# A change to a kernel

A Trainium2 kernel in raw Bass. Each change is traced through the code before it is run; then its result is given, and at the end why.

## The kernel

This version passes the check below. Parts that the changes do not touch are left out, as marked.

~~~python
from contextlib import ExitStack
import numpy as np
import concourse.bass as bass
from concourse import mybir
ALU = mybir.AluOpType
ACT = mybir.ActivationFunctionType
F32 = mybir.dt.float32
F32R = mybir.dt.float32r
BF16 = mybir.dt.bfloat16
U32 = mybir.dt.uint32
I32 = mybir.dt.int32
AX = mybir.AxisListType
P = 128
BATCH, SEQ = 16, 256
PAIR = 2
TOK = PAIR * SEQ
TILES = TOK // P
PASSES = BATCH // PAIR
HEADS, HD = 16, 8
GROUPS, QUAD = 4, 32
HPG = HEADS // GROUPS
V1 = HD + 1
V2 = 2 * V1
EXPERTS = 8
# ... lines 25 to 27 left out
MQH, MQD = 4, 32
MV1 = MQD + 1
BANKS = 4
SLOTS = 64
NEG = -1.0e30
RANK, QGROUP = 32, 16
LIN_EPS = 1e-5
CLIP = float(np.float32(1.0) - np.float32(1e-7))
# ... lines 36 to 47 stand in the diff
    "moe0": [("router", EXPERTS), ("rbias", EXPERTS), ("w1", EXPERTS * FF0), ("b1", EXPERTS * CH0),
             ("w2", EXPERTS * FF0), ("b2", P)],
# ... lines 50 to 59 left out
ONCE = ("masks", "lora")
LOADS = {"const": ("const",), "masks": ("masks",), "first": ("causal0",), "moe0": ("moe0",), "front": ("causal1", "mqa", "moe1"),
         "lora": ("lora",), "back": ("qlora", "linear"), "late": ("causal2", "mlp", "arccos")}
def columns():
    out, at = {}, 0
    for stage, parts in STAGES.items():
        first, names = at, {}
# ... lines 67 to 78 left out
    def __init__(self, sem, counts, ahead=0):
        self.sem, self.base, self.total, self.ahead = sem, {}, 0, ahead
# ... lines 81 to 83 left out
    def at(self, turn, stage, n=1):
        return turn.count(self.total, self.ahead + self.base[stage] + n)
# ... lines 86 to 89 left out
CAUSAL = ("causal0", "causal1", "causal2")
HEADED_STAGES = ("causal0", "causal1", "linear", "causal2")
ATTENTION = HEADED_STAGES + ("mqa", "arccos")
NORMS = {
# ... lines 94 to 107 left out
TWICE = ("mqa", "causal2")
# ... lines 109 to 113 left out
ESETS = PAIR * HPG
TRIOS = (3, 3, 2)
CSETS = GROUPS * len(TRIOS)
HEADW = SEQ + P
QSETS = PAIR * 2
WROWS = 2 * EXPERTS
UNITS = PAIR * 2
UHEADS = HEADS // 2
ARC_STEPS = 6
FSETS = EXPERTS * 2
REGION = 62688
# ... lines 125 to 132 left out
def weave(runs, halves):
    if runs:
        for half in halves:
# ... lines 136 to 139 left out
    for half in halves:
        for _ in half:
            pass
# ... lines 143 to 149 stand in the diff
class Region:
    def __init__(self, nc, ctx, name, size):
        self.nc, self.ctx, self.name, self.size = nc, ctx, name, size
        ctx.enter_context(nc.sbuf_tensor(f"{name}_region", [P, size // 4], F32))
        self.base = nc.sbuf_base - size
        self.v18 = ctx.enter_context(nc.sbuf_tensor(f"{name}_v18", [P, TILES, HEADS, V2], F32))
        self.ps = ctx.enter_context(nc.psum_tensor(f"{name}_ps", [P, BANKS, 512], F32))
# ... lines 157 to 162 left out
class Half:
    def __init__(self, region, name, parts, passes):
        nc = region.nc
        stages = {n for _, n in parts} | {"load"}
        self.front, self.region, self.passes = parts is FRONT, region, passes
# ... lines 168 to 176 left out
        def rounded(buf, shape, first=0):
            return nc.alloc_sbuf_tensor_at(f"{name}_{buf}", shape, F32R, offset=region.base + used[1] + 4 * first)
        used = [0, 0]
        def signal(sig, counts, ahead=0):
            mine = {s: n for s, n in counts.items() if s in stages}
            if not mine:
                return None
            slot = ALIKE.get(sig, sig)
            out = Signal(region.sem(slot), mine, region.spent.get(slot, ahead))
            region.spent[slot] = out.ahead + passes * out.total
            return out
        self.ps = region.ps
        self.x = sb("x", [P, TOK])
        self.z = sb("z", [P, TOK])
        self.xn = sb("xn", [P, TOK])
# ... lines 192 to 196 left out
        self.q4r, self.k4r = qkr[:, 0:GROUPS, :], qkr[:, GROUPS:, :]
        self.wbc = self.qk
        self.v18 = region.v18
        self.v9 = self.v18[:, :, :, 0:V1]
        if self.front:
# ... lines 202 to 204 left out
            scratch = sb("scratch", [P, 7 * TOK])
# ... lines 206 to 209 left out
        else:
            self.vs = sb("vs", [P, 2, UHEADS, V1])
            self.nsum = sb("nsum", [P, 2, UHEADS])
            scratch = sb("cosines", [P, 2 * 2 * UHEADS * SEQ])
# ... lines 214 to 221 left out
        self.parts["arccos"] = [] if self.front else [self.y[:], self.z[:], self.sq[:], self.cen[:]]
        self.recip = {s: scratch[:, 0:TOK] for s in HEADED_STAGES}
# ... lines 224 to 230 stand in the diff
            self.back_to_tok = self.qk[:, 4:8, :].rearrange("p a c -> p (a c)")
            self.slot_of = self.split_parts[:, :].rearrange("p (n c) -> p n c", c=SLOTS)
# ... lines 233 to 249 left out
        self.norm_sq = signal("norm_sq", {n: 1 for n in norms})
        self.norm_var = signal("norm_var", {n: 1 for n in norms})
# ... lines 252 to 266 stand in the diff
        self.max_pair = signal("max_pair", {s: 1 for s in CAUSAL + ("mqa",)})
# ... lines 268 to 277 stand in the diff
        self.den_ln = signal("den_ln", {s: 1 for s in HEADED_STAGES + ("arccos",)})
        self.rden_ready = signal("rden_ready", {s: 1 for s in HEADED_STAGES + ("arccos",)})
        self.den_step = signal("den_step", {"mqa": 2 * PAIR})
        self.y_ready = signal("y_ready", {"mqa": PAIR})
# ... lines 282 to 289 left out
        self.gap_ready = signal("gap_ready", {"moe1": 1})
        self.gap_exp = signal("gap_exp", {"moe1": 1})
# ... lines 292 to 302 left out
        self.wT_ps = signal("wT_ps", {"moe1": 1})
# ... lines 304 to 313 left out
        self.arc_raw = signal("arc_raw", {"arccos": 2})
        self.arc_sq = signal("arc_sq", {"arccos": 2})
        self.arc_norm_ps = signal("arc_norm_ps", {"arccos": 2})
# ... lines 317 to 330 left out
def build(nc, x_dram, w_dram, qw_dram, out_dram):
    cols, width = columns()
    with ExitStack() as ctx:
        def sb(name, shape, dt=F32):
            return ctx.enter_context(nc.sbuf_tensor(name, shape, dt))
        def sem(name):
            return ctx.enter_context(nc.semaphore(name))
        skip = cols["const"][0]
# ... lines 339 to 345 stand in the diff
        weff_int = nc.alloc_sbuf_tensor_at("weff_int", [P, 6 * P], I32, offset=nc.sbuf_base - 4 * 6 * P)
        ident_bf, mask_q, before_bf = (sb(n, [P, P], BF16) for n in ("ident_bf", "mask_q", "before_bf"))
# ... lines 348 to 351 left out
        handed = [sb(f"handed{i}", [P, TOK]) for i in range(2)]
        one, two = Region(nc, ctx, "one", REGION), Region(nc, ctx, "two", REGION)
# ... lines 354 to 360 stand in the diff
            if stage in ONCE:
                return once_at(stage)[:, at - cols[stage][0]:at - cols[stage][0] + n]
            return wts[:, at - skip:at - skip + n]
        def C(name):
            return W("const", name)
# ... lines 366 to 376 left out
        def weights_of(s):
            return loaded[group[s]], 16 * len(LOADS[group[s]])
# ... lines 379 to 381 left out
        def centre_bank(n):
            return 3 if n in TWICE else 0
        def norm_pe(pe, h, turn, n):
            src, _, centred, _, _, gain = NORMS[n]
# ... lines 386 to 397 left out
        def norm_act(act, h, turn, n):
            src, _, centred, eps, _, _ = NORMS[n]
# ... lines 400 to 425 left out
        def norm_dve(dve, h, turn, n):
            src, dst, centred, _, _, gain = NORMS[n]
# ... lines 428 to 452 left out
        def take_over_dve(dve, h, turn):
# ... lines 454 to 464 left out
            dve.wait_ge(h.resid.sem, h.resid.at(turn, "load"))
            nc.vector.tensor_copy(handed[0][:], handed[1][:]).then_inc(moved, 1)
        def rows(j, n):
            return slice(QUAD * j, QUAD * j + n)
        def values_pe(h, bank, w, n):
            for t in range(TILES):
                last = nc.tensor.matmul(h.ps[:, bank, t * n:(t + 1) * n], h.xn[:, t * P:(t + 1) * P], w,
                                        start=True, stop=True)
            last.then_inc(h.v_ps.sem, 1)
        def headed_project_pe(pe, h, turn, s):
# ... lines 475 to 538 stand in the diff
            return (b, 0, P, 0, GROUPS, js) if part == 0 else (b, 1, SEQ, 2 * (part - 1), 2, js)
        def max_pe(pe, h, turn, s):
            for m in range(MSETS):
                yield
                b, qt, keys, g0, ng, js = mset(m)
                if m == 0:
                    yield
                    pe.wait_ge(h.q_ready.sem, h.q_ready.at(turn, s, 2))
                    pe.wait_ge(h.k_ready.sem, h.k_ready.at(turn, s, 2))
                    pe.wait_ge(h.v_ready.sem, h.v_ready.at(turn, s))
# ... lines 549 to 573 left out
        def max_dve(dve, h, turn, s):
            for m in range(MSETS):
                yield
                b, qt, keys, g0, ng, js = mset(m)
# ... lines 578 to 582 left out
                into = max_columns(h, slice(2 * b + qt, 2 * b + qt + 1), 0)[:, 0, js, g0:g0 + ng]
# ... lines 584 to 595 left out
        def trio(e):
            g, i = e // len(TRIOS), e % len(TRIOS)
            first = sum(TRIOS[:i])
            return g, [(n // HPG, n % HPG) for n in range(first, first + TRIOS[i])]
        def causal_scores_pe(pe, h, turn, s):
            for e in range(CSETS + 1):
                yield
                if e < CSETS:
                    g, heads = trio(e)
# ... lines 605 to 624 left out
                    last.then_inc(h.score_ps.sem, 1)
                if e > 0:
                    yield from causal_pv_pe(pe, h, turn, s, e - 1)
        def causal_pv_pe(pe, h, turn, s, e):
            g, heads = trio(e)
            yield
            pe.wait_ge(h.probs_ready.sem, h.probs_ready.at(turn, s, e + 1))
            if e % len(TRIOS) == 0:
                if g > 0:
                    pe.wait_ge(h.part_ready.sem, h.part_ready.at(turn, s, g))
# ... lines 635 to 638 left out
            for k, (b, j) in enumerate(heads):
                last = nc.tensor.matmul(h.ps[rows(j, V2), 3, b * SEQ + P:(b + 1) * SEQ], h.v18[:, 2 * b + 1, GROUPS * j + g, :],
# ... lines 641 to 699 stand in the diff
                n = TRIOS[e % len(TRIOS)]
                if e % len(TRIOS) == 1 and e > 1:
# ... lines 702 to 704 left out
                act.wait_ge(h.score_ps.sem, h.score_ps.at(turn, s, e + 1))
                if e >= 2:
                    act.wait_ge(h.pv_ps.sem, h.pv_ps.at(turn, s, e - 1))
                nc.scalar.activation(h.probs[:, e % 2, 0:n * HEADW].rearrange("p (k c) -> p k c", c=HEADW),
                                     h.ps[:, 0:n, 0:HEADW], ACT.Exp, scale=float(HD) ** -0.5).then_inc(h.probs_ready.sem, 1)
        def causal_parts_dve(dve, h, turn, s):
# ... lines 711 to 745 stand in the diff
        def heads_out_pe(pe, h, turn, s):
            yield
            pe.wait_ge(h.part_ready.sem, h.part_ready.at(turn, s, UNITS if s == "arccos" else HPG))
            for bank, pick, done in ((1, "den", h.den_ps), (0, "dense", h.yT_ps)):
                for j in range(HPG):
                    if s == "arccos":
# ... lines 752 to 758 stand in the diff
            nc.tensor.matmul(h.ps[:, 1, :], W(s, "o"), h.xn[:], start=True, stop=True).then_inc(h.o_ps.sem, 1)
        def heads_out_act(act, h, turn, s):
# ... lines 761 to 765 left out
            if s == "linear":
                nc.scalar.activation(recip, h.ps[:, 1, :], ACT.Ln, bias=C("lin_eps")).then_inc(h.den_ln.sem, 1)
# ... lines 768 to 796 left out
        def headed_act(act, h, turn, s):
            yield from headed_project_act(act, h, turn, s)
            if s in CAUSAL:
# ... lines 800 to 806 stand in the diff
        def headed_dve(dve, h, turn, s):
# ... lines 808 to 816 left out
        def mqa_norm_dve(dve, h, turn, s, b):
            heads, dims = MQH, MQD
            yield
            dve.wait_ge(h.pv_ps.sem, h.pv_ps.at(turn, s, QSETS // PAIR * (b + 1)))
            o = h.ps[:, 3, 0:2 * heads * (dims + 1)].rearrange("p (h d) -> p h d", d=dims + 1)
            r = h.rden[:, b, :].unsqueeze(2)
            nc.vector.tensor_copy(r, o[:, :, dims:]).then_inc(h.den_step.sem, 1)
# ... lines 824 to 844 left out
        def mqa_pe(pe, h, turn, s):
# ... lines 846 to 872 left out
            for e in range(QSETS + 1):
# ... lines 874 to 891 left out
                if e > 0:
# ... lines 893 to 897 left out
                    for i in range(2):
                        for qt in range(2):
                            c = (qt * MQH + 2 * jp + i) * MV1
                            for kt in range(2):
                                w = (i * 2 + kt) * SEQ + qt * P
                                last = nc.tensor.matmul(h.ps[:, 3, c:c + MV1], h.probs[:, (e - 1) % 2, w:w + P],
                                                        h.v33[:, 2 * b + kt, :], start=(kt == 0), stop=(kt == 1),
                                                        skip_group_check=True)
# ... lines 906 to 955 left out
                nc.tensor.matmul(h.ps[:, bank, :], C("blk8"), square[:], start=True, stop=True).then_inc(h.arc_norm_ps.sem, 1)
# ... lines 957 to 995 left out
        def arccos_pv_pe(pe, h, turn, s, u):
# ... lines 997 to 1007 left out
            last.then_inc(h.pv_ps.sem, 1)
        def arccos_act(act, h, turn, s):
            yield
            for i, (bias, ps_sig, raw, square) in enumerate((("bq", h.q_ps, h.y, h.sq), ("bk", h.k_ps, h.z, h.cen))):
                yield
                act.wait_ge(ps_sig.sem, ps_sig.at(turn, s))
                nc.scalar.activation(raw[:], h.ps[:, i, :], ACT.Identity, bias=W(s, bias)).then_inc(h.arc_raw.sem, 1)
                yield
                act.wait_ge(h.arc_raw.sem, h.arc_raw.at(turn, s, i + 1))
                nc.scalar.activation(square[:], raw[:], ACT.Square).then_inc(h.arc_sq.sem, 1)
            yield
            for i, rn in enumerate((h.sq, h.xn)):
# ... lines 1020 to 1022 left out
                nc.scalar.activation(rn[:], rn[:], ACT.Ln, scale=float(2 ** 20)).then_inc(h.arc_ln.sem, 1)
                yield
# ... lines 1025 to 1031 stand in the diff
                    yield
                    act.wait_ge(h.head_ps.sem, h.head_ps.at(turn, s, 2 * i + c + 1))
# ... lines 1034 to 1036 left out
            for u in range(UNITS):
                cosines = h.cosines[:, u % 2, :]
                for n, (func, scale, bias, in_table) in enumerate(steps):
# ... lines 1040 to 1047 left out
                    else:
                        nc.scalar.activation(cosines, cosines, func, scale=scale, bias=C(bias)).then_inc(h.arc_pass.sem, 1)
# ... lines 1050 to 1500 left out
                pe.wait_ge(h.norm_out.sem, h.norm_out.at(turn, "qlora"))
# ... lines 1502 to 1518 left out
                                 bias=W("qlora", "beta")[:, i:i + 1]).then_inc(h.gelu_ready.sem, 1)
        def block_dve(dve, h, turn, s):
# ... lines 1521 to 1528 left out
            out, done = (h.z, h.resid) if i < 2 else (h.y, h.lin_sum)
# ... lines 1530 to 1536 left out
        def table(name):
# ... lines 1538 to 1540 left out
        def run(eng, runs, stage_of, before_back=None):
            def half(h, parts, turn):
# ... lines 1543 to 1553 left out
        def _(sp):
            def load(s):
                first, end, _ = cols[s]
                into = once_at(s) if s in ONCE else wts[:, first - skip:end - skip]
                sp.dma_start(into, w_dram[:, first:end]).then_inc(loaded[group[s]], 16)
            def load_x(p, tokens):
                if not isinstance(p, Turn):
                    p = Turn(None, p)
                sp.wait_ge(one_front.resid.sem, one_front.resid.at(p, "load"))
# ... lines 1563 to 1572 left out
            for s in ("causal0", "moe0", "causal1", "mqa", "moe1"):
                load(s)
# ... lines 1575 to 1585 stand in the diff
                store(two_back, Turn(i, 0), bass.ds(i * TOK, TOK))
            for p in range(PASSES - 3, PASSES - 1):
# ... lines 1588 to 1591 left out
        def _(pool):
            for h in (one_front, two_front):
                nc.gpsimd.memset(h.v18[:], 1.0).then_inc(consts_ready, 1)
                nc.gpsimd.memset(h.negm[:], 0.0).then_inc(consts_ready, 1)
# ... lines 1596 to 1602 stand in the diff
                last = nc.tensor.matmul(two_back.ps[:, i // 4, i % 4 * P:(i % 4 + 1) * P],
                                        W("lora", "la")[0:RANK, i * P:(i + 1) * P],
# ... lines 1605 to 1611 stand in the diff
            pe.wait_ge(consts_ready, CONSTS)
            run(pe, PE_RUNS, {"norm": norm_pe, "causal": headed_pe, "linear": headed_pe, "mqa": mqa_pe, "moe0": moe0_pe,
                     "moe1": moe1_pe, "mlp": mlp_pe, "arccos": arccos_pe, "block": block_pe}, lora_pe)
        @block.scalar
        def _(act):
            act.wait_ge(loaded["const"], 16)
            act.wait_ge(consts_ready, CONSTS)
            run(act, ACT_RUNS, {"norm": norm_act, "causal": headed_act, "linear": headed_act, "mqa": mqa_act, "moe0": moe0_act,
                      "moe1": moe1_act, "mlp": mlp_act, "arccos": arccos_act, "block": block_act})
        def dequant_dve(dve):
# ... lines 1622 to 1624 left out
            nc.vector.tensor_scalar(weff[:], weff[:], 1.0 / 7.5, -1.0, ALU.mult, ALU.add).then_inc(dequant_step, 1)
            dve.wait_ge(dequant_step, 2)
            dve.wait_ge(loaded["lora"], 16)
            nc.vector.tensor_tensor(weff[:], weff[:], W("lora", "scale"), ALU.mult).then_inc(dequant_step, 1)
# ... lines 1629 to 1633 left out
        def _(dve):
# ... lines 1635 to 1637 left out
            nc.vector.tensor_copy(mask_q[:], W("masks", "mask_q")).then_inc(consts_ready, 1)
            nc.vector.tensor_copy(before_bf[:], W("masks", "before")).then_inc(consts_ready, 1)
            nc.vector.tensor_copy(max_rows[:], C("max_rows")).then_inc(consts_ready, 1)
            nc.vector.tensor_copy(ones_bf[:], W("masks", "ones")[:, 0:1]).then_inc(consts_ready, 1)
            for name in picks:
                nc.vector.tensor_copy(picks[name][:], C(name)).then_inc(consts_ready, 1)
            nc.vector.tensor_copy(expert_rows[:], C("expert_rows")).then_inc(consts_ready, 1)
# ... lines 1645 to 1649 left out
def _constants():
    p = np.arange(P)
    head, dim = p // HD, p % HD
# ... lines 1653 to 1655 left out
    den = np.zeros((P, HPG, P), np.float32)
    for first in (0, V1):
        den[QUAD * (head // HPG) + first + HD, head % HPG, p] = 1.0
# ... lines 1659 to 1664 stand in the diff
    keep = (~later.T).astype(np.float32)
    q_low, k_low, m_low, w_low = p % QUAD // 16, p % 16 // HD, p % 2, p % WROWS // EXPERTS
    p_low = (p % QUAD >= V1).astype(np.float32)
    def col(v):
        return np.broadcast_to(np.asarray(v, np.float32), (P,))[:, None]
    return {"ident": np.eye(P, dtype=np.float32), "blk8": (head[:, None] == head[None, :]).astype(np.float32),
# ... lines 1671 to 1674 left out
            "m_low": col(m_low), "m_sign": col(2 * m_low - 1),
            "p_low": col(p_low), "p_sign": col(2 * p_low - 1),
# ... lines 1677 to 1686 stand in the diff
    return w.transpose(1, 0, 2).reshape(w.shape[1], -1)
def _chunks(w):
    n, h, o = w.shape
    return w.reshape(n, h // P, P, o).transpose(2, 0, 1, 3).reshape(P, -1)
def kernel(**inputs):
# ... lines 1692 to 1699 stand in the diff
    b3 = a["L3_attn_b_qkv"]
    both = {n: np.concatenate([a[f"L1_ffn_e{n}"], a[f"L1_ffn_s{n}"][None]], 0) for n in ("W1", "W2", "W3")}
    parts = {
# ... lines 1703 to 1707 left out
        "causal1": headed(a["L1_attn_Wq"].T, a["L1_attn_Wk"].T, a["L1_attn_Wv"].T, a["L1_attn_Wo"].T),
        "mqa": {"g": a["L1_ffn_g1"][:, None], "q": a["L1_ffn_Wq"].T, "k": np.tile(a["L1_ffn_Wkc"].T, (1, MQH)),
# ... lines 1710 to 1716 stand in the diff
                "down": _chunks(a["L2_ffn_down_w"].T[None])},
        "arccos": {"q": qkv3[:, 0:P], "k": qkv3[:, P:2 * P], "v": qkv3[:, 2 * P:], "o": a["L3_attn_w_out"].T,
# ... lines 1719 to 1734 left out
~~~

## The check

Each version is built for the chip and then run in the instruction-level simulator with its race detector on. The run must end, and the outputs must be finite and agree with the reference within bounds. A version can fail by a data race, a semaphore race, a deadlock, NaN or inf, wrong values, a read of memory that it has not written, or a refusal by the build. The simulator fills memory that was never written with NaN and refuses most reads of bytes that still belong to an earlier tile.

## Change 1, to the kernel above

~~~diff
--- before.py
+++ after.py
@@ -36,12 +36,13 @@
 CLIP_LO = float(np.float32(-1.0) + np.float32(1e-7))
 GEO_POWER = -3.2
 LN_EXP = "natural_log_exp_and_others"
-HEADED = [("q", GROUPS * P), ("k", GROUPS * P), ("v", P), ("o", P)]
+HEADED = [("q", P), ("k", P), ("v", P), ("o", P)]
+SPLITS = ("q_of_high", "q_of_low", "k_of_high", "k_of_low")
 STAGES = {
     "masks": [("mask_q", P), ("before", P), ("ones", P)],
     "lora": [("scale", 6 * P), ("la", 6 * P), ("lb", 6 * P)],
     "const": [("ident", P), ("blk8", P), ("esel", GROUPS * P), ("keep_k", P), ("mean", P), ("centre", P),
-              ("den", HPG * P), ("dense", HPG * P),
+              ("den", HPG * P), ("dense", HPG * P), *((n, GROUPS * P) for n in SPLITS),
               ("max_rows", GROUPS), ("q_low", 1), ("q_sign", 1), ("k_low", 1), ("k_sign", 1), ("m_low", 1), ("m_sign", 1), ("w_low", 1), ("w_sign", 1), ("p_low", 1), ("p_sign", 1), ("expert_rows", EXPERTS),
               ("iota", SLOTS + 1), ("eps5", 1), ("eps6", 1), ("eps56", 1), ("half", 1), ("one", 1), ("ln1024", 1), ("lin_eps", 1)],
     "causal0": HEADED,
@@ -143,7 +144,7 @@
 def in_turn(parts, turn, stage_of):
     for kind, name in parts:
         yield from stage_of[kind](turn, name)
-ALIKE = {"rect_ready": "den_step", "full_ready": "y_ready", "arc_raw": "gap_ready", "arc_sq": "gap_exp", "arc_norm_ps": "wT_ps",
+ALIKE = {"rect_ready": "den_step", "token_keys": "y_ready", "arc_raw": "gap_ready", "arc_sq": "gap_exp", "arc_norm_ps": "wT_ps",
          "arc_floor": "chosen_ready", "arc_ln": "wT_high", "arc_rn": "wT_ready", "arc_unit": "place_ps", "cos_ready": "gate_ready",
          "head_ps": "xT_ps", "nsum_step": "xT_high", "vs_ready": "xT_ready", "lin_ps": "disp_ready", "gelu_ready": "xd_ps",
          "lin_sum": "xd_ready", "negm_clear": "hid_rest", "arc_pass": "dispw_ready"}
@@ -224,7 +225,9 @@
         self.recip["arccos"] = self.q4[:, 0, :]
         self.probs = scratch[:, 0:6 * TOK].rearrange("p (s c) -> p s c", s=2)
         self.high = scratch[:, 0:GROUPS * TOK].rearrange("p (g t) -> p g t", g=GROUPS)
-        self.rect = scratch[:, GROUPS * TOK:2 * GROUPS * TOK].rearrange("p (g t) -> p g t", g=GROUPS) if not self.front else None
+        if not self.front:
+            state = scratch[:, 14 * TOK:16 * TOK].rearrange("p (n b c) -> p n b c", n=4, b=PAIR)
+            self.rect, self.keys_tok, self.state_y, self.state_d = (state[:, n] for n in range(4))
         if self.front:
             self.tok_high, self.tok_low = qkr[:, 0, :], qkr[:, 1, :]
             self.slot_out = self.qk[:, 2:4, :].rearrange("p a c -> p (a c)")
@@ -252,15 +255,15 @@
         self.norm_ln = signal("norm_ln", {n: 2 if n in TWICE else 1 for n in norms})
         self.norm_rstd = signal("norm_rstd", {n: 2 if n in TWICE else 1 for n in norms})
         self.norm_out = signal("norm_out", {n: 2 if n in TWICE else 1 for n in norms})
-        self.q_ps = signal("q_ps", {s: 2 for s in HEADED_STAGES} | {"mqa": 1, "arccos": 1})
-        self.k_ps = signal("k_ps", {s: 2 for s in HEADED_STAGES} | {"mqa": 1, "arccos": 1})
-        self.v_ps = signal("v_ps", {s: 1 for s in ATTENTION})
-        self.q_high = signal("q_high", {s: 2 for s in HEADED_STAGES + ("arccos",)})
-        self.k_high = signal("k_high", {s: 2 for s in HEADED_STAGES + ("arccos",)})
-        self.rect_ready = signal("rect_ready", {"linear": 4})
+        self.q_ps = signal("q_ps", {s: 3 for s in HEADED_STAGES} | {"mqa": 1, "arccos": 1})
+        self.k_ps = signal("k_ps", {s: 4 if s == "linear" else 3 for s in HEADED_STAGES} | {"mqa": 1, "arccos": 1})
+        self.v_ps = signal("v_ps", {s: 2 if s == "linear" else 1 for s in ATTENTION})
+        self.q_split = signal("q_split", {s: 2 for s in HEADED_STAGES + ("arccos",)})
+        self.k_split = signal("k_split", {s: 2 for s in HEADED_STAGES + ("arccos",)})
+        self.rect_ready = signal("rect_ready", {"linear": 1})
         self.q_ready = signal("q_ready", {s: 2 for s in HEADED_STAGES + ("arccos",)} | {"mqa": 1})
         self.k_ready = signal("k_ready", {s: 2 for s in HEADED_STAGES + ("arccos",)} | {"mqa": 1})
-        self.v_ready = signal("v_ready", {s: 1 for s in ATTENTION})
+        self.v_ready = signal("v_ready", {s: 2 if s == "linear" else 1 for s in ATTENTION})
         self.max_ps = signal("max_ps", {s: MSETS for s in CAUSAL} | {"mqa": 2 * TILES})
         self.max_done = signal("max_done", {s: MSETS for s in CAUSAL} | {"mqa": 2 * TILES})
         self.negm_clear = signal("negm_clear", {"causal2": 1})
@@ -268,10 +271,10 @@
         self.negm_high = signal("negm_high", {s: 1 for s in CAUSAL + ("mqa",)})
         self.negm_ps = signal("negm_ps", {s: 1 for s in CAUSAL + ("mqa",)})
         self.negm_ready = signal("negm_ready", {s: 1 for s in CAUSAL + ("mqa",)})
-        self.score_ps = signal("score_ps", {s: CSETS for s in CAUSAL} | {"linear": 2 * ESETS, "mqa": QSETS, "arccos": 2 * UNITS})
-        self.probs_ready = signal("probs_ready", {s: CSETS for s in CAUSAL} | {"linear": ESETS, "mqa": QSETS})
-        self.full_ready = signal("full_ready", {"linear": ESETS})
-        self.pv_ps = signal("pv_ps", {s: CSETS for s in CAUSAL} | {"linear": ESETS, "mqa": QSETS, "arccos": UNITS})
+        self.score_ps = signal("score_ps", {s: CSETS for s in CAUSAL} | {"linear": CSETS, "mqa": QSETS, "arccos": 2 * UNITS})
+        self.probs_ready = signal("probs_ready", {s: CSETS for s in CAUSAL} | {"linear": CSETS, "mqa": QSETS})
+        self.token_keys = signal("token_keys", {"linear": 1})
+        self.pv_ps = signal("pv_ps", {s: CSETS for s in CAUSAL} | {"linear": CSETS, "mqa": QSETS, "arccos": UNITS})
         self.part_high = signal("part_high", {s: HPG for s in HEADED_STAGES})
         self.part_ready = signal("part_ready", {s: HPG for s in HEADED_STAGES} | {"arccos": UNITS})
         self.den_ps = signal("den_ps", {s: 1 for s in HEADED_STAGES + ("arccos",)})
@@ -339,7 +342,7 @@
         wts = sb("wts", [P, width - skip])
         wts_base = nc.sbuf_base - 4 * (width - skip)
         picks = {}
-        for n in ("den", "dense"):
+        for n in ("den", "dense") + SPLITS:
             first = cols["const"][2][n][0] - skip
             picks[n] = nc.alloc_sbuf_tensor_at(f"picks_{n}", [P, HPG * P], F32R, offset=wts_base + 4 * first)
         weff = sb("weff", [P, 6 * P])
@@ -354,7 +357,7 @@
         one_front, two_front = Half(one, "front", FRONT, PASSES - 1), Half(two, "front2", FRONT, 1)
         two_back, one_back = Half(two, "back", BACK, PASSES - 1), Half(one, "back2", BACK, 1)
         def once_at(s):
-            first = cols["arccos" if s == "masks" else "causal2"][0] - skip
+            first = cols["linear"][0] - skip + (cols["lora"][1] - cols["lora"][0] if s == "masks" else 0)
             return wts[:, first:first + cols[s][1] - cols[s][0]]
         def W(stage, name):
             at, n = cols[stage][2][name]
@@ -475,64 +478,90 @@
             yield
             pe.wait_ge(*weights_of(s))
             pe.wait_ge(h.norm_out.sem, h.norm_out.at(turn, s))
+            nc.tensor.matmul(h.ps[:, 0, :], W(s, "q"), h.xn[:], start=True, stop=True).then_inc(h.q_ps.sem, 1)
+            nc.tensor.matmul(h.ps[:, 1, :], W(s, "k"), h.xn[:], start=True, stop=True).then_inc(h.k_ps.sem, 1)
+            values_pe(h, 2, W(s, "v"), P)
+            if s == "linear":
+                for b in range(PAIR):
+                    last = nc.tensor.matmul(h.ps[:, 3, b * P:(b + 1) * P], h.xn[:, 2 * b * P:(2 * b + 1) * P], W(s, "k"),
+                                            start=True, stop=True)
+                last.then_inc(h.k_ps.sem, 1)
+            yield
+            pe.wait_ge(h.q_split.sem, h.q_split.at(turn, s, 2))
+            pe.wait_ge(h.k_split.sem, h.k_split.at(turn, s, 2))
+            pe.wait_ge(h.v_ready.sem, h.v_ready.at(turn, s))
+            if s == "linear":
+                pe.wait_ge(h.token_keys.sem, h.token_keys.at(turn, s))
+                pe.wait_ge(h.rect_ready.sem, h.rect_ready.at(turn, s))
+            if s in TWICE:
+                pe.wait_ge(h.norm_out.sem, h.norm_out.at(turn, s, 2))
+            spread_pe(h, 0, ("q_of_high", "q_of_low"), h.q_ps)
+            yield
+            pe.wait_ge(h.q_ready.sem, h.q_ready.at(turn, s, 2))
+            spread_pe(h, 2, ("k_of_high", "k_of_low"), h.k_ps)
+        def spread_pe(h, first, tables, done):
             for g in range(GROUPS):
-                if g == centre_bank(s) and s in TWICE:
-                    pe.wait_ge(h.norm_out.sem, h.norm_out.at(turn, s, 2))
-                last = nc.tensor.matmul(h.ps[:, g, :], W(s, "q")[:, g * P:(g + 1) * P], h.xn[:], start=True, stop=True)
+                for i, table in enumerate(tables):
+                    last = nc.tensor.matmul(h.ps[:, g, :], picks[table][:, g * P:(g + 1) * P], halves_of(h, first + i),
+                                            start=(i == 0), stop=(i == 1))
                 if g % 2:
-                    last.then_inc(h.q_ps.sem, 1)
-            yield
-            for g in range(GROUPS):
-                if g % 2 == 0:
-                    yield
-                    pe.wait_ge(h.q_ready.sem, h.q_ready.at(turn, s, g // 2 + 1))
-                last = nc.tensor.matmul(h.ps[:, g, :], W(s, "k")[:, g * P:(g + 1) * P], h.xn[:], start=True, stop=True)
-                if g % 2:
-                    last.then_inc(h.k_ps.sem, 1)
-            yield
-            pe.wait_ge(h.k_ready.sem, h.k_ready.at(turn, s, 1))
-            values_pe(h, 0, W(s, "v"), P)
+                    last.then_inc(done.sem, 1)
+        def halves_of(h, n):
+            return h.split_parts[:, n * TOK:(n + 1) * TOK]
         def high_act(act, ps, high, sign, done):
             nc.scalar.activation(high.bitcast(F32R), ps, ACT.Copy, scale=C(sign)).then_inc(done.sem, 1)
         def split_dve(dve, ps, high, low, out, done):
             nc.vector.scalar_tensor_tensor(out=out, in0=ps, scalar=C(low), in1=high, op0=ALU.mult, op1=ALU.subtract)\
                 .then_inc(done.sem, 1)
         def headed_project_act(act, h, turn, s):
-            for i, (ps_sig, sign, high) in enumerate(((h.q_ps, "q_sign", h.q_high), (h.k_ps, "k_sign", h.k_high))):
-                yield
-                for c in range(2):
-                    two = slice(2 * c, 2 * c + 2)
-                    yield
-                    act.wait_ge(ps_sig.sem, ps_sig.at(turn, s, c + 1))
-                    if s == "linear":
-                        nc.scalar.activation(h.rect[:, two, :], h.ps[:, two, :], ACT.Relu).then_inc(h.rect_ready.sem, 1)
-                        yield
-                        act.wait_ge(h.rect_ready.sem, h.rect_ready.at(turn, s, 2 * i + c + 1))
-                        high_act(act, h.rect[:, two, :], h.high[:, two, :], sign, high)
-                    else:
-                        high_act(act, h.ps[:, two, :], h.high[:, two, :], sign, high)
+            rounded = ACT.Relu if s == "linear" else ACT.Copy
+            for i, (ps_sig, split) in enumerate(((h.q_ps, h.q_split), (h.k_ps, h.k_split))):
+                yield
+                act.wait_ge(ps_sig.sem, ps_sig.at(turn, s))
+                nc.scalar.activation(halves_of(h, 2 * i), h.ps[:, i, :], rounded).then_inc(split.sem, 1)
             yield
             act.wait_ge(h.v_ps.sem, h.v_ps.at(turn, s))
-            values = h.ps[:, 0, :].rearrange("p (h d) -> p h d", d=HD)
+            values = h.ps[:, 2, :].rearrange("p (h d) -> p h d", d=HD)
             nc.scalar.activation(h.v18[:].rearrange("p t h (c d) -> p (t h) c d", c=2)[:, :, :, 0:HD],
                                  values.unsqueeze(2).broadcast_to([P, TILES * HEADS, 2, HD]), ACT.Copy).then_inc(h.v_ready.sem, 1)
+            if s == "linear":
+                yield
+                act.wait_ge(h.k_ps.sem, h.k_ps.at(turn, s, 2))
+                nc.scalar.activation(h.keys_tok, h.ps[:, 3, 0:PAIR * P].rearrange("p (b c) -> p b c", b=PAIR), ACT.Relu)\
+                    .then_inc(h.token_keys.sem, 1)
+            for ps_sig, into, ready in ((h.q_ps, h.q4r, h.q_ready), (h.k_ps, h.k4r, h.k_ready)):
+                yield
+                act.wait_ge(ps_sig.sem, ps_sig.at(turn, s, 3 if s == "linear" and ps_sig is h.k_ps else 2))
+                nc.scalar.activation(into[:, 0:2, :], h.ps[:, 0:2, :], ACT.Copy).then_inc(ready.sem, 1)
         def headed_project_dve(dve, h, turn, s):
-            src = h.rect if s == "linear" else h.ps
-            yield
-            yield from split_queries_dve(dve, h, turn, s, src)
-            yield
-            yield from split_keys_dve(dve, h, turn, s, src)
+            for i, split in enumerate((h.q_split, h.k_split)):
+                yield
+                dve.wait_ge(split.sem, split.at(turn, s, 1))
+                if s == "linear":
+                    nc.vector.scalar_tensor_tensor(out=halves_of(h, 2 * i + 1), in0=h.ps[:, i, :], scalar=0.0,
+                                                   in1=halves_of(h, 2 * i).bitcast(F32), op0=ALU.max, op1=ALU.subtract)\
+                        .then_inc(split.sem, 1)
+                else:
+                    nc.vector.tensor_tensor(halves_of(h, 2 * i + 1), h.ps[:, i, :], halves_of(h, 2 * i).bitcast(F32), ALU.subtract)\
+                        .then_inc(split.sem, 1)
+            if s == "linear":
+                nc.vector.tensor_scalar(h.rect, h.ps[:, 0, :].rearrange("p (b t c) -> p b t c", b=PAIR, t=2)[:, :, 1, :],
+                                        0.0, None, ALU.max).then_inc(h.rect_ready.sem, 1)
+            for ps_sig, into, ready in ((h.q_ps, h.q4r, h.q_ready), (h.k_ps, h.k4r, h.k_ready)):
+                yield
+                dve.wait_ge(ps_sig.sem, ps_sig.at(turn, s, 4 if s == "linear" and ps_sig is h.k_ps else 3))
+                nc.vector.tensor_copy(into[:, 2:4, :], h.ps[:, 2:4, :]).then_inc(ready.sem, 1)
         def split_queries_dve(dve, h, turn, s, src):
             for c in range(2):
                 two = slice(2 * c, 2 * c + 2)
                 yield
-                dve.wait_ge(h.q_high.sem, h.q_high.at(turn, s, c + 1))
+                dve.wait_ge(h.q_split.sem, h.q_split.at(turn, s, c + 1))
                 split_dve(dve, src[:, two, :], h.high[:, two, :], "q_low", h.q4r[:, two, :], h.q_ready)
         def split_keys_dve(dve, h, turn, s, src):
             for c in range(2):
                 two = slice(2 * c, 2 * c + 2)
                 yield
-                dve.wait_ge(h.k_high.sem, h.k_high.at(turn, s, c + 1))
+                dve.wait_ge(h.k_split.sem, h.k_split.at(turn, s, c + 1))
                 split_dve(dve, src[:, two, :], h.high[:, two, :], "k_low", h.k4r[:, two, :], h.k_ready)
         def mset(m):
             b, part, js = m // 6, m // 2 % 3, slice(2 * (m % 2), 2 * (m % 2) + 2)
@@ -641,59 +670,54 @@
                                         h.probs[:, e % 2, k * HEADW + SEQ:(k + 1) * HEADW],
                                         start=False, stop=True, skip_group_check=True)
             last.then_inc(h.pv_ps.sem, 1)
-        def diagonal_at(g, t):
-            return slice(t * TOK + g * P, t * TOK + (g + 1) * P)
-        def full_at(g):
-            return slice(2 * TOK + g * P, 2 * TOK + (g + 1) * P)
         def linear_scores_pe(pe, h, turn, s):
-            for e in range(ESETS + 1):
-                yield
-                if e < ESETS:
-                    b, j = e % PAIR, e // PAIR
-                    r = rows(j, QUAD)
+            for e in range(CSETS + 1):
+                if e < CSETS:
+                    g, heads = trio(e)
+                    yield
                     if e > 0:
-                        yield
                         pe.wait_ge(h.probs_ready.sem, h.probs_ready.at(turn, s, e))
                     else:
                         pe.wait_ge(h.q_ready.sem, h.q_ready.at(turn, s, 2))
                         pe.wait_ge(h.k_ready.sem, h.k_ready.at(turn, s, 2))
-                        pe.wait_ge(h.v_ready.sem, h.v_ready.at(turn, s))
-                    tile0, tile1 = slice(b * SEQ, b * SEQ + P), slice(b * SEQ + P, (b + 1) * SEQ)
-                    for bank, kt, qt in ((0, tile0, tile0), (1, tile1, tile1), (2, tile0, tile1)):
-                        if bank == 2 and e > 0:
-                            yield
-                            pe.wait_ge(h.full_ready.sem, h.full_ready.at(turn, s, e))
-                        for g in range(GROUPS):
-                            last = nc.tensor.matmul(h.ps[:, bank, g * P:(g + 1) * P], h.k4r[r, g, kt], h.q4r[r, g, qt],
-                                                    start=True, stop=True, skip_group_check=True)
-                        if bank > 0:
-                            last.then_inc(h.score_ps.sem, 1)
+                    for t in range(2):
+                        for k, (b, j) in enumerate(heads):
+                            tile = slice(b * SEQ + t * P, b * SEQ + (t + 1) * P)
+                            last = nc.tensor.matmul(h.ps[:, k, t * P:(t + 1) * P], h.k4r[rows(j, QUAD), g, tile],
+                                                    h.q4r[rows(j, QUAD), g, tile], start=True, stop=True, skip_group_check=True)
+                    last.then_inc(h.score_ps.sem, 1)
+                if e == 0:
+                    for b in range(PAIR):
+                        last = nc.tensor.matmul(h.ps[:, 3, b * HEADS * V1:(b + 1) * HEADS * V1], h.keys_tok[:, b, :],
+                                                h.v9[:, 2 * b, :, :], start=True, stop=True)
+                    last.then_inc(h.v_ps.sem, 1)
                 if e > 0:
                     yield from linear_pv_pe(pe, h, turn, s, e - 1)
         def clear_ps(bank):
             nc.tensor.matmul(bank, ident_bf[:], zero_bf[:].broadcast_to([P, TOK]), start=True, stop=False,
                              skip_group_check=True)
         def linear_pv_pe(pe, h, turn, s, e):
-            b, j = e % PAIR, e // PAIR
+            g, heads = trio(e)
             yield
             pe.wait_ge(h.probs_ready.sem, h.probs_ready.at(turn, s, e + 1))
-            pe.wait_ge(h.full_ready.sem, h.full_ready.at(turn, s, e + 1))
-            if b == 0:
-                if j > 0:
-                    pe.wait_ge(h.part_ready.sem, h.part_ready.at(turn, s, j))
+            if e == 0:
+                pe.wait_ge(h.v_ready.sem, h.v_ready.at(turn, s, 2))
+            if e % len(TRIOS) == 0:
+                if g > 0:
+                    pe.wait_ge(h.part_ready.sem, h.part_ready.at(turn, s, g))
                 clear_ps(h.ps[:, 3, :])
-            pw = h.probs[:, e % 2, :]
-            for g in range(GROUPS):
-                hd = HPG * g + j
-                out = h.ps[rows(g, V2), 3, b * SEQ:(b + 1) * SEQ]
-                first, second = h.v18[:, 2 * b, hd, :], h.v18[:, 2 * b + 1, hd, :]
-                nc.tensor.matmul(out[:, 0:P], first, pw[:, diagonal_at(g, 0)], start=False, stop=False,
-                                 skip_group_check=True)
-                nc.tensor.matmul(out[:, P:SEQ], first, pw[:, full_at(g)], start=False, stop=False,
-                                 skip_group_check=True)
-                last = nc.tensor.matmul(out[:, P:SEQ], second, pw[:, diagonal_at(g, 1)], start=False, stop=True,
-                                        skip_group_check=True)
+            for t in range(2):
+                for k, (b, j) in enumerate(heads):
+                    last = nc.tensor.matmul(h.ps[rows(j, V2), 3, b * SEQ + t * P:b * SEQ + (t + 1) * P],
+                                            h.v18[:, 2 * b + t, GROUPS * j + g, :],
+                                            h.probs[:, e % 2, (2 * k + t) * P:(2 * k + t + 1) * P],
+                                            start=False, stop=True, skip_group_check=True)
             last.then_inc(h.pv_ps.sem, 1)
+        def linear_state_pe(pe, h, turn, s, bank, state):
+            for b in range(PAIR):
+                last = nc.tensor.matmul(h.ps[:, bank, b * SEQ + P:(b + 1) * SEQ], state[:, b, :], h.rect[:, b, :],
+                                        start=False, stop=(b == 1), skip_group_check=True)
+            return last
         def causal_exp_act(act, h, turn, s):
             for e in range(CSETS):
                 yield
@@ -711,35 +735,42 @@
             for g in range(GROUPS - 1):
                 yield
                 yield from headed_part_dve(dve, h, turn, s, g)
-        def linear_full_act(act, h, turn, s):
-            for e in range(ESETS):
-                yield
-                act.wait_ge(h.score_ps.sem, h.score_ps.at(turn, s, 2 * e + 2))
-                if e >= 2:
-                    act.wait_ge(h.pv_ps.sem, h.pv_ps.at(turn, s, e - 1))
-                nc.scalar.activation(h.probs[:, e % 2, 2 * TOK:], h.ps[:, 2, :], ACT.Copy).then_inc(h.full_ready.sem, 1)
-                if e >= PAIR and e % PAIR == 0:
-                    yield from headed_part_act(act, h, turn, s, e // PAIR - 1)
+        def linear_parts_act(act, h, turn, s):
+            for g in range(HPG - 1):
+                yield from headed_part_act(act, h, turn, s, g)
         def linear_mask_dve(dve, h, turn, s):
-            keep = C("keep_k").unsqueeze(1).broadcast_to([P, 2 * GROUPS, P])
-            for e in range(ESETS):
-                yield
-                dve.wait_ge(h.score_ps.sem, h.score_ps.at(turn, s, 2 * e + 1))
+            for e in range(CSETS):
+                n = TRIOS[e % len(TRIOS)]
+                yield
+                dve.wait_ge(h.score_ps.sem, h.score_ps.at(turn, s, e + 1))
                 if e >= 2:
                     dve.wait_ge(h.pv_ps.sem, h.pv_ps.at(turn, s, e - 1))
-                nc.vector.tensor_tensor(h.probs[:, e % 2, 0:2 * TOK].rearrange("p (n q) -> p n q", q=P),
-                                        h.ps[:, 0:2, :].rearrange("p b (g q) -> p (b g) q", q=P), keep, ALU.mult)\
+                keep = C("keep_k").unsqueeze(1).unsqueeze(1).broadcast_to([P, n, 2, P])
+                nc.vector.tensor_tensor(h.probs[:, e % 2, 0:n * SEQ].rearrange("p (k t q) -> p k t q", t=2, q=P),
+                                        h.ps[:, 0:n, 0:SEQ].rearrange("p k (t q) -> p k t q", q=P), keep, ALU.mult)\
                     .then_inc(h.probs_ready.sem, 1)
-                if e >= PAIR and e % PAIR == 0:
-                    yield from headed_part_dve(dve, h, turn, s, e // PAIR - 1)
+                if e == 0:
+                    yield
+                    linear_state_dve(dve, h, turn, s)
+                if e % len(TRIOS) == 1 and e > 1:
+                    yield from headed_part_dve(dve, h, turn, s, e // len(TRIOS) - 1)
+        def linear_state_dve(dve, h, turn, s):
+            dve.wait_ge(h.v_ps.sem, h.v_ps.at(turn, s, 2))
+            state = h.ps[:, 3, 0:PAIR * HEADS * V1].rearrange("p (n d) -> p n d", d=V1)
+            own = C("blk8").unsqueeze(1).broadcast_to([P, PAIR, P]).rearrange("p b (h d) -> p b h d", d=HD)
+            each = state.rearrange("p (b h) d -> p b h d", b=PAIR)
+            nc.vector.tensor_tensor(h.state_y.rearrange("p b (h d) -> p b h d", d=HD), each[:, :, :, 0:HD], own, ALU.mult)
+            nc.vector.tensor_tensor(h.state_d.rearrange("p b (h d) -> p b h d", d=HD),
+                                    each[:, :, :, HD:V1].broadcast_to([P, PAIR, HEADS, HD]), own, ALU.mult)\
+                .then_inc(h.v_ready.sem, 1)
         def headed_part_dve(dve, h, turn, s, j):
             yield
-            dve.wait_ge(h.pv_ps.sem, h.pv_ps.at(turn, s, (len(TRIOS) if s in CAUSAL else PAIR) * (j + 1)))
+            dve.wait_ge(h.pv_ps.sem, h.pv_ps.at(turn, s, len(TRIOS) * (j + 1)))
             dve.wait_ge(h.part_high.sem, h.part_high.at(turn, s, j + 1))
             split_dve(dve, h.ps[:, 3, :], h.part_hi, "p_low", h.split_parts[:, j * TOK:(j + 1) * TOK], h.part_ready)
         def headed_part_act(act, h, turn, s, j):
             yield
-            act.wait_ge(h.pv_ps.sem, h.pv_ps.at(turn, s, (len(TRIOS) if s in CAUSAL else PAIR) * (j + 1)))
+            act.wait_ge(h.pv_ps.sem, h.pv_ps.at(turn, s, len(TRIOS) * (j + 1)))
             if j > 0:
                 act.wait_ge(h.part_ready.sem, h.part_ready.at(turn, s, j))
             high_act(act, h.ps[:, 3, :], h.part_hi, "p_sign", h.part_high)
@@ -752,7 +783,10 @@
                         part, chosen = h.parts[s][j], picks[pick][:, j * P:(j + 1) * P].bitcast(F32)
                     else:
                         part, chosen = h.split_parts[:, j * TOK:(j + 1) * TOK], picks[pick][:, j * P:(j + 1) * P]
-                    last = nc.tensor.matmul(h.ps[:, bank, :], chosen, part, start=(j == 0), stop=(j == HPG - 1))
+                    last = nc.tensor.matmul(h.ps[:, bank, :], chosen, part, start=(j == 0),
+                                            stop=(j == HPG - 1 and s != "linear"), skip_group_check=True)
+                if s == "linear":
+                    last = linear_state_pe(pe, h, turn, s, bank, h.state_d if pick == "den" else h.state_y)
                 last.then_inc(done.sem, 1)
             yield
             pe.wait_ge(h.yT_ready.sem, h.yT_ready.at(turn, s))
@@ -800,7 +834,7 @@
                 yield from max_act(act, h, turn, s)
                 yield from causal_exp_act(act, h, turn, s)
             else:
-                yield from linear_full_act(act, h, turn, s)
+                yield from linear_parts_act(act, h, turn, s)
             yield
             yield from headed_part_act(act, h, turn, s, HPG - 1)
             yield from heads_out_act(act, h, turn, s)
@@ -1025,7 +1059,7 @@
                 table(LN_EXP)
                 act.wait_ge(h.arc_ln.sem, h.arc_ln.at(turn, s, i + 1))
                 nc.scalar.activation(rn[:], rn[:], ACT.Exp, scale=-0.5, bias=C("ln1024")).then_inc(h.arc_rn.sem, 1)
-            for i, (sign, high) in enumerate((("q_sign", h.q_high), ("k_sign", h.k_high))):
+            for i, (sign, high) in enumerate((("q_sign", h.q_split), ("k_sign", h.k_split))):
                 yield
                 for c in range(2):
                     two = slice(2 * c, 2 * c + 2)
@@ -1575,11 +1609,10 @@
             load_x(0, slice(2 * TOK, 3 * TOK))
             load("lora")
             sp.dma_start(weff_int[:], qw_dram).then_inc(qint_loaded, 16)
-            for s in ("qlora", "linear"):
-                load(s)
+            load("qlora")
             sp.wait_ge(weff_ready, 1)
             sp.sem_inc(wait_carrier)
-            for s in ("causal2", "mlp", "arccos"):
+            for s in ("linear", "causal2", "mlp", "arccos"):
                 load(s)
             with sp.Fori(0, PASSES - 3) as i:
                 load_x(Turn(i, 1), bass.ds(i * TOK + 3 * TOK, TOK))
@@ -1596,7 +1629,7 @@
                 nc.gpsimd.memset(h.v33[:], 1.0).then_inc(consts_ready, 1)
             nc.gpsimd.memset(zero_bf[:], 0.0).then_inc(consts_ready, 1)
             nc.gpsimd.memset(spare[:], 0.0).then_inc(out_stored, 16)
-        CONSTS = 15
+        CONSTS = 19
         def lora_pe(pe):
             pe.wait_ge(loaded["lora"], 16)
             for i in range(6):
@@ -1605,7 +1638,6 @@
                                         W("lora", "lb")[0:RANK, i * P:(i + 1) * P], start=True, stop=True)
             last.then_inc(lora_ps, 1)
             pe.wait_ge(weff_ready, 1)
-            pe.wait_ge(*weights_of("qlora"))
         @block.tensor
         def _(pe):
             pe.wait_ge(loaded["const"], 16)
@@ -1659,6 +1691,10 @@
     dense = np.zeros((P, HPG, P), np.float32)
     for first in (0, V1):
         dense[QUAD * (head // HPG) + first + dim, head % HPG, p] = 1.0
+    splits = {n: np.zeros((P, GROUPS, P), np.float32) for n in SPLITS}
+    for i in range(QUAD // HD):
+        for n, mine in (("q_of_high", i < 2), ("q_of_low", i >= 2), ("k_of_high", i % 2 == 0), ("k_of_low", i % 2 == 1)):
+            splits[n][p, head % GROUPS, QUAD * (head // GROUPS) + HD * i + dim] = float(mine)
     later = (p[None, :] > p[:, None])
     zero = np.zeros((P, P), np.float32)
     mask_q = np.where(later, NEG, 0.0).astype(np.float32)
@@ -1677,10 +1713,8 @@
             "w_low": col(w_low), "w_sign": col(2 * w_low - 1),
             "expert_rows": (p[:, None] % EXPERTS == np.arange(EXPERTS)[None, :]).astype(np.float32),
             "iota": np.tile(np.arange(SLOTS + 1, dtype=np.float32), (P, 1)), "eps5": col(1e-5), "eps6": col(1e-6), "eps56": col(1e-11),
-            "half": col(0.5), "one": col(1.0), "ln1024": col(np.log(1024.0)), "lin_eps": col(LIN_EPS), "den": den.reshape(P, -1), "dense": dense.reshape(P, -1)}
-def _quadrants(w, rows_first):
-    heads = w.reshape(P, HPG, GROUPS, HD).transpose(0, 2, 1, 3) if rows_first else w.reshape(P, GROUPS, HPG, HD)
-    return np.tile(heads[:, :, :, None, :], (1, 1, 1, QUAD // HD, 1)).reshape(P, GROUPS * P)
+            "half": col(0.5), "one": col(1.0), "ln1024": col(np.log(1024.0)), "lin_eps": col(LIN_EPS), "den": den.reshape(P, -1), "dense": dense.reshape(P, -1),
+            **{n: t.reshape(P, -1) for n, t in splits.items()}}
 def _rows(v):
     return np.broadcast_to(v.reshape(1, -1), (P, v.size))
 def _side(w):
@@ -1692,8 +1726,8 @@
     import concourse.bacc as bacc
     from concourse.bass_utils import run_bass_kernel_spmd
     a = {k: np.asarray(v) for k, v in inputs.items()}
-    def headed(q, k, v, o, rows_first=True):
-        return {"q": _quadrants(q, rows_first), "k": _quadrants(k, rows_first), "v": v, "o": o}
+    def headed(q, k, v, o):
+        return {"q": q, "k": k, "v": v, "o": o}
     def tall(w):
         return np.concatenate([w, np.zeros((P - w.shape[0], w.shape[1]), w.dtype)], 0)
     qkv2, lin, qkv3 = a["L2_ffn_qkv_w"].T, a["L2_attn_wqkv"], a["L3_attn_w_qkv"].T
@@ -1710,7 +1744,7 @@
                 "v": a["L1_ffn_Wvc"].T, "o": a["L1_ffn_Wo"].T},
         "moe1": {"g": a["L1_ffn_g2"][:, None], "router": a["L1_ffn_Wr"].T, "rbias": _rows(a["L1_ffn_expert_bias"]),
                  **{n.lower(): _side(both[n].transpose(0, 2, 1)) for n in ("W1", "W3", "W2")}},
-        "linear": headed(lin[:, 0:P], lin[:, P:2 * P], lin[:, 2 * P:], a["L2_attn_wo"], rows_first=False),
+        "linear": headed(lin[:, 0:P], lin[:, P:2 * P], lin[:, 2 * P:], a["L2_attn_wo"]),
         "causal2": {"g": a["L2_ffn_n1_w"][:, None],
                     **headed(qkv2[:, 0:P], qkv2[:, P:2 * P], qkv2[:, 2 * P:], a["L2_ffn_o_w"].T)},
         "mlp": {"g": a["L2_ffn_n2_w"][:, None], "router": a["L2_ffn_gate_w"].T, "up": a["L2_ffn_up_w"].T,
~~~

### Trace

1. Diff, in order.
- HEADED q and k shrink from 512 to 128 columns. Const gains four 512-column tables (SPLITS).
- ALIKE: token_keys replaces full_ready.
- Back half: `state` is scratch columns 14*TOK to 16*TOK, cut into rect, keys_tok, state_y, state_d.
- Signals: q_ps 3, k_ps 3 or 4, v_ps and v_ready 2 for linear, q_split, k_split, rect_ready 1, CSETS counts.
- picks gains four names; once_at moves lora and masks to the linear columns.
- headed_project_* is rewritten: banks 0 to 3, split_parts, q4r/k4r.
- Linear attention becomes diagonal scores (banks 0 to 2) plus a state in bank 3.
- heads_out_pe adds state matmuls to banks 1 and 0.
- linear loads after weff_ready; CONSTS is 19; the qlora wait leaves lora_pe; the host tables change.

2. Constants. `for name in picks` now copies six tables instead of two, so there are four more increments: 15 + 4 = 19. Each table has GROUPS*P = 512 columns, matching `[P, HPG * P]`. Const grows by 2048 columns and four headed stages shed 768 each (3072), so wts shrinks by 1024 columns (4 KiB).

3. Projection PSUM. PE writes bank 0 (q), 1 (k), 2 (v, 4 × 128 columns) and, for linear, 3 (token keys, 256 columns). Can ACT and DVE meet in bank 0? DVE waits `split.at(turn, s, 1)`, ACT's increment after its read. ACT is then on bank 1 while DVE is on bank 0. The rect read of bank 0 follows on DVE and ACT never returns there before the spread. Spread q overwrites all banks only after q_split 2, k_split 2, v_ready 1, and for linear token_keys and rect_ready. All five readers are covered.

4. TWICE: causal2's centring uses bank 3. `norm_out.at(turn, s, 2)` precedes spread_pe, and banks 0 to 2 were already written before that wait in the old code. Bank 3 is touched earlier only if `s == "linear"`, which is not in TWICE.

5. Counts. q_ps: 1 direct, then g=1 and g=3, total 3; ACT waits 2, DVE waits 3. k_ps for linear: 1, token keys 2, spread 3 and 4; ACT waits 3, DVE 4. For causal the waits are 2 and 3. q_ready gets one increment from ACT and one from DVE, and every printed wait asks for 2, so neither can stand in for the other. ACT reads banks 0:2 while PE fills 2 and 3, and DVE takes 2:4. Spread k waits for q_ready 2.

6. Arithmetic of the spread. Head h goes to group h%4, quadrant h//4. Query blocks are high, high, low, low; key blocks high, low, high, low. Their 32-row product is (qh+ql)(kh+kl). For linear, high is relu and low is `max(ps,0) - high`, so signs agree. v18 index `GROUPS * j + g` is the same head, and den/dense use head%4 as part and head//4 as quadrant.

7. split_parts now holds the halves. Could it be live? It is next written by part 0, after all scores of g=0, hence after the spread. Prior PE readers precede q_ps on PE's queue. Its allocation is left out, but parts were already live alongside q4r, k4r, probs and part_hi, so it cannot overlap those.

8. Scratch: cosines is 2*2*8*256 = 8192 = 16*TOK columns. state takes 1024 = 4*2*128. probs ends at 6*TOK and high at 4*TOK. No overlap shows.

9. Linear loop, e=0. PE waits q_ready 2 and k_ready 2, so bank 3 has been drained by DVE, then writes scores and the state (2 × 144 = 288 columns). The second `start=True` clears bits, not data, as the Trainium skill's PSUM page states, so the first state survives. DVE masks, waits v_ps 2, and writes state_y and state_d, v_ready 2. PE waits v_ready 2 before clear_ps of bank 3. This closes the bank reuse.

10. Middle, e=4. PE scores 4 needs probs_ready 4. Then pv 3 needs part_ready 1. DVE mask 4 needs score_ps 5, already issued, and pv_ps 3 (sets 0 to 2). After e=4 (4%3==1) DVE does part 0. No cycle. Parts 1 and 2 follow e=7 and e=10. ACT asks pv_ps 3, 6, 9, then 12. The last PE trip, e=12, does pv 11 only.

11. Row tiles: is a bank hit from two row tiles at once? Bank k gets one j per set, for both t; the next set waits probs_ready. The PSUM rule on different row tiles holds.

12. State meaning. Tile 0 keys times v9 give [channel, head, 9]; blk8 keeps the own head. Column 8 is the ones column, so state_d is the key sum. `state[:, b, :]` against rect (tile 1 queries) adds into `b*SEQ+P:(b+1)*SEQ`, the missing full block. The j=0 dense/den matmul with start=True set the whole bank's bits, so it adds.

13. Operands: mask and state tensor_tensor have three free dims and one PSUM input, within the limit of one. The matmul's rhs v9 is [P,16,9] into a flat 144-column output; sizes agree. Whether the builder wants the same rank is not shown.

14. Loads. lora covers linear onward, 2304 columns, masks the 384 after. linear is loaded after `sp.wait_ge(weff_ready, 1)`, which follows lora's readers. The mask copies come early on DVE. The full column order and mlp width are left out.

15. Removed `pe.wait_ge(*weights_of("qlora"))`. weff_ready does not prove that the qlora DMA landed, and ACT reads `W("qlora","beta")`. Whether norm_pe or the block code waits for that group is in lines left out. This stays open as a possible race, but nothing printed establishes it.

16. Weave: PE_RUNS and ACT_RUNS are unchanged while the yield counts change. The interleaving of two halves could in principle cross. The run tables are left out.

17. Weighing. The riskiest new access is the state in bank 3, closed by `pe.wait_ge(h.v_ready.sem, h.v_ready.at(turn, s, 2))`. Steps 15 and 16 hold the remaining doubt, first a race on qlora weights, then a hang. The printed lines forecast a pass.

Verdict before the run: it passes the check (chance of passing: 66 in 100).

### Result

The version passed the check.

## Why change 1 passed

A near version failed with a data race:

~~~text
PsumBankConflict: PSUM bank conflict (core 0): PE WRITE(two_ps) and the earlier PE WRITE(two_ps) both use PSUM bank 4, partitions 0-31, and nothing orders them: the earlier instruction is PE instruction #2015 and engine PE is only synchronized with PE instructions through #2014. PSUM collision: two Tensor Engine matmuls from different row tiles (stationary operands at SBUF partitions 0 and 64, tiling mode 32x128) write the same PSUM bank quadrant (partitions 0-127 and 0-127) without ordering. The PE array runs different row tiles of one tiling mode concurrently; on trn2 this is NRT error 1004 (PSUM_COLLISION) at 4 or more fp32 columns per matmul and silently wrong sums at 1-2 columns.
[cut]
~~~

From that version to this one (the hunks that bear on the fault; 5 others are left out):

~~~diff
--- before.py
+++ after.py
@@ -671,10 +671,8 @@
                                         start=False, stop=True, skip_group_check=True)
             last.then_inc(h.pv_ps.sem, 1)
-        def diagonal_at(j, t):
-            return slice(t * TOK + j * P, t * TOK + (j + 1) * P)
         def linear_scores_pe(pe, h, turn, s):
-            for e in range(ESETS + 1):
-                if e < ESETS:
-                    b, g = e % PAIR, e // PAIR
+            for e in range(CSETS + 1):
+                if e < CSETS:
+                    g, heads = trio(e)
                     yield
                     if e > 0:
@@ -683,14 +681,13 @@
                         pe.wait_ge(h.q_ready.sem, h.q_ready.at(turn, s, 2))
                         pe.wait_ge(h.k_ready.sem, h.k_ready.at(turn, s, 2))
-                    for first in range(2):
-                        for j in range(HPG):
-                            t = (first + j) % 2
+                    for t in range(2):
+                        for k, (b, j) in enumerate(heads):
                             tile = slice(b * SEQ + t * P, b * SEQ + (t + 1) * P)
-                            last = nc.tensor.matmul(h.ps[:, t, j * P:(j + 1) * P], h.k4r[rows(j, QUAD), g, tile],
+                            last = nc.tensor.matmul(h.ps[:, k, t * P:(t + 1) * P], h.k4r[rows(j, QUAD), g, tile],
                                                     h.q4r[rows(j, QUAD), g, tile], start=True, stop=True, skip_group_check=True)
                     last.then_inc(h.score_ps.sem, 1)
                 if e == 0:
                     for b in range(PAIR):
-                        last = nc.tensor.matmul(h.ps[:, 2, b * HEADS * V1:(b + 1) * HEADS * V1], h.keys_tok[:, b, :],
+                        last = nc.tensor.matmul(h.ps[:, 3, b * HEADS * V1:(b + 1) * HEADS * V1], h.keys_tok[:, b, :],
                                                 h.v9[:, 2 * b, :, :], start=True, stop=True)
                     last.then_inc(h.v_ps.sem, 1)
~~~

The riskiest place is the row-tiled score matmuls of `linear_scores_pe`. Their stationary operand `h.k4r[rows(j, QUAD), g, tile]` starts at partition 32j, so different j are different row tiles.

The near version wrote `h.ps[:, t, j * P:(j + 1) * P]` with `t = (first + j) % 2`. In the first pass j=0 and j=2 both go to bank 0 of the region, from partitions 0 and 64. The message gives exactly that: `stationary operands at SBUF partitions 0 and 64`, bank 4 of `two_ps`, likely that region's first bank. Alternating t kept only neighbouring matmuls of one pass apart; at the seam, j=3 of the first pass and j=0 of the second both write bank 1. Queue order does not order row tiles.

This version writes `h.ps[:, k, t * P:(t + 1) * P]` with `for k, (b, j) in enumerate(heads)`. Bank k gets one head, hence one row tile, for both t. The next set first waits `h.probs_ready.at(turn, s, e)`, which DVE raises after reading the previous set's scores.

The older kernel was protected by `r = rows(j, QUAD)`, one j for a whole set. The rule comes from the message and from the skill's PSUM page: row tiles of one mode may not write one bank × quadrant together. Bank 3 holds for another reason: `h.v_ready.at(turn, s, 2)` precedes `clear_ps`.

On a chip. No chip run of this version is shown, and a pass in the simulator leaves that open.

The trace in hindsight. The forecast was right. Step 11 decided it: "Bank k gets one j per set, for both t; the next set waits probs_ready" is the property the near version lacked. Step 17 ranked the bank 3 state as riskiest instead.

Step 3, "All five readers are covered", is miscounted. For linear there are seven reads before the spread: ACT on banks 0, 1, 2 and 3, DVE on 0, 1 and 0 again for `h.rect`. Five waits cover them.

Step 7 (where `split_parts` lies), step 14 (column order, who raises `weff_ready`), step 15 (the dropped qlora wait) and step 16 (run tables) rested on left-out lines. The pass settles 13, 15 and 16 for the simulated build and run.

To carry over. When matmuls with 32-row stationary slices are regrouped, list the start partition and output bank of each one between two waits: matmuls from different row tiles of one tiling mode need different PSUM banks or quadrants, or a completed wait or an explicit drain between them.
